# A change to a kernel

A Trainium2 kernel in raw Bass. Each change is traced through the code before it is run; then its result is given, and at the end why.

## The inputs

The reference program's inputs, by name, type and shape:

~~~text
L0_attn_x: float32 [2, 1024, 512]
L0_attn_Wu: float32 [512, 512]
L0_attn_bu: float32 [512]
L0_attn_Wv: float32 [512, 512]
L0_attn_bv: float32 [512]
L0_attn_Wg1: float32 [128, 512]
L0_attn_bg1: float32 [128]
L0_attn_Wg2: float32 [512, 128]
L0_attn_bg2: float32 [512]
L0_attn_conv_w: float32 [512, 1, 3]
L0_attn_conv_b: float32 [512]
L0_ffn_gate_weight: float32 [8, 512]
L0_ffn_wi: float32 [8, 512, 2048]
L0_ffn_wo: float32 [8, 2048, 512]
~~~

## The kernel

This version passes the check below. Parts that the changes do not touch are left out, as marked.

~~~python
from contextlib import ExitStack
import concourse.bass as bass
from concourse import mybir
ALU = mybir.AluOpType
ACT = mybir.ActivationFunctionType
F32 = mybir.dt.float32
F32R = mybir.dt.float32r
BF16 = mybir.dt.bfloat16
I32 = mybir.dt.int32
AX_X = mybir.AxisListType.X
P = 128
BATCH, SEQ, D = 2, 1024, 512
T = BATCH * SEQ
TILES = T // P
DC = D // P
E, INTER = 8, 2048
CAP = 320
SLOTS = E * CAP
# ... lines 19 to 25 stand in the diff
BATCHES = 2
SPLIT = (8, 12)
HALF_B = (12, 14)
VISITED = (2, 6)
MOST = 12
PAIR = 2
PAIRED = TILES // PAIR
RING_T = 8
RING_P = RING_T // PAIR
LT = 4
NW = len(WIDTHS)
# ... lines 37 to 41 left out
PAIRS = INTER // 512
HALF = 256
# ... lines 44 to 49 left out
ICS = HALF // P
# ... lines 51 to 58 left out
def build_kernel(nc, x, wuT, wvT, wg1T, wg2T, small_in, wi, wo, out):
# ... lines 60 to 63 left out
    with ExitStack() as ctx:
        base = (nc.sbuf_base + 31) // 32 * 32
        top = [base]
# ... lines 67 to 73 left out
        def put(name, shape, dt):
            t = at(name, shape, dt, top[0])
            top[0] += size(shape, dt)
            return t
# ... lines 78 to 87 left out
        ones = put("ones", [P, P], BF16)
# ... lines 89 to 92 left out
        fold = put("fold", [P, E], F32)
        mean_w = put("mean_w", [P, P], F32)
        gates = put("gates", [P, DC, STRIP], F32)
        small = put("small", [P, SMALL], F32)
        expo = put("expo", [P, TILES], F32)
        mv = put("mv", [P, TILES, 2], F32)
        var = put("var", [P, TILES], F32)
        neg_mean = put("neg_mean", [P, TILES], F32)
        facts = put("facts", [P, TILES, FACTS], F32)
        rstd, shift = facts[:, :, RSTD], facts[:, :, SHIFT]
# ... lines 103 to 108 stand in the diff
        table = put("table", [P, Q, FACTS], F32)
        away = put("away", [P, Q], F32)
        src = put("src", [P, Q], I32)
        dst = put("dst", [P, Q], I32)
        src_now = put("src_now", [P, 2, CHUNKS], I32)
        dst_now = put("dst_now", [P, 2, CHUNKS], I32)
        facts_now = put("facts_now", [P, 2, CHUNKS, FACTS], F32)
        carry = put("carry", [P, DC], F32)
        stats = put("stats", [P, GROUP, 6], F32)
        row_stats = put("row_stats", [P, TILES, 6], F32)
        one_col = put("one_col", [P, 1], F32)
        shared = top[0]
        raw_wi = [put(f"raw_wi{k}", [P, DC, UNIT], F32) for k in range(2)]
        raw_wo = [put(f"raw_wo{k}", [P, DC, UNIT], F32) for k in range(2)]
        wih = put("wih", [P, 2, DC, HALF], F32R)
        wil = put("wil", [P, 2, DC, HALF], F32R)
        woh = put("woh", [P, 2, ICS, D], F32R)
# ... lines 126 to 133 stand in the diff
        ffn_top = top[0]
        rows = [at(f"rows{k}", [P, CHUNKS, D], F32, a_xt + 20 * KB + k * size([P, CHUNKS, D], F32)) for k in range(2)]
        dn = at("dn", [P, CHUNKS, D], F32, a_xn)
        raw_u = [at(f"raw_u{k}", [P, DC, D], F32, a_xt + 8 * KB * k) for k in range(2)]
        raw_g1 = at("raw_g1", [P, DC, DH], F32, a_xt + 16 * KB)
        raw_g2 = at("raw_g2", [P, D], F32, a_xt + 18 * KB)
        top[0] = shared
        xT = put("xT", [P, DC, SEQ + 2], F32)
        glh = put("glh", [P, 2, DC, GT], F32R)
        a_xTt = top[0]
# ... lines 144 to 166 left out
        acc = [ctx.enter_context(nc.psum_tensor(f"acc{k}", [P, 512], F32)) for k in range(4)]
        psH = [ctx.enter_context(nc.psum_tensor(f"psH{k}", [P, 512], F32)) for k in range(2)]
        psT = [ctx.enter_context(nc.psum_tensor(f"psT{k}", [P, 512], F32)) for k in range(2)]
        ps_logitT = [acc[k][:, 0:PT] for k in (0, 1)]
        ps_logit = [acc[k][:, 0:MOST * E].rearrange("p (t e) -> p t e", e=E) for k in (2, 3)]
        ps_taken = acc[0][:, 0:E]
        ps_rank = [k[:, P:P + MOST * E].rearrange("p (t e) -> p t e", e=E) for k in (acc[2], psH[1])]
        ps_mean = acc[0][:, 0:E]
        ps_table = psH[0][:, 0:Q * FACTS].rearrange("p (f q) -> p q f", q=Q)
        def sem(name):
            return ctx.enter_context(nc.semaphore(name))
        class Layer:
            def __init__(self, n):
# ... lines 180 to 199 left out
                self.dn_done = sem(f"dn_done{n}")
                self.wi_in = [sem(f"wi_in{n}_{k}") for k in range(2)]
                self.wo_in = [sem(f"wo_in{n}_{k}") for k in range(2)]
                self.wi_hi = sem(f"wi_hi{n}")
                self.wi_lo = sem(f"wi_lo{n}")
                self.wo_hi = sem(f"wo_hi{n}")
                self.wo_lo = sem(f"wo_lo{n}")
                self.h_ready = sem(f"h_ready{n}")
                self.gelu_done = sem(f"gelu_done{n}")
                self.ht_hi = sem(f"ht_hi{n}")
# ... lines 210 to 216 stand in the diff
                self.outT_done = sem(f"outT_done{n}")
                self.out_dve = sem(f"out_dve{n}")
                self.kept = sem(f"kept{n}")
                self.res_out = sem(f"res_out{n}")
                self.last_T = sem(f"last_T{n}")
        layers = [Layer(0), Layer(1)]
        x_tile = [sem(f"x_tile{j}") for j in range(GROUP)]
        x_in = [sem(f"x_in{p}") for p in range(GROUP // PAIR, PAIRED)]
        small_loaded = sem("small_loaded")
        w_raw_in = sem("w_raw_in")
# ... lines 227 to 230 left out
        pool_const = sem("pool_const")
        banks_set = sem("banks_set")
# ... lines 233 to 268 left out
        TURNED = (acc[0], acc[1], psH[1], psH[0])
        HELD = [(2, psH[1]), (0, psT[0]), (1, psT[1])]
# ... lines 271 to 284 left out
        def _(sp):
# ... lines 286 to 291 left out
            def load_wi(s, e, u, k):
                sp.dma_start(raw_wi[k][:, :, :],
                             wi[bass.ds(e, 1), :, u * UNIT:(u + 1) * UNIT]
                             .rearrange("a (c p) i -> p (a c) i", p=P)).then_inc(s.wi_in[k], 16)
            def load_wo(s, e, u, k):
                sp.dma_start(raw_wo[k][:, :, :],
                             wo[bass.ds(e, 1), u * UNIT:(u + 1) * UNIT, :]
                             .rearrange("a (c p) d -> p (a c) d", p=P)).then_inc(s.wo_in[k], 16)
            for n, s in enumerate(layers):
# ... lines 301 to 353 left out
        def _(pool):
            pool.memset(ones[:, :], 1.0).then_inc(pool_const, 1)
            pool.memset(ident[:, :], 0.0).then_inc(pool_const, 1)
            pool.memset(tri[:, :], 1.0).then_inc(pool_const, 1)
            pool.memset(mean_w[:, :], 1.0 / D).then_inc(pool_const, 1)
            pool.memset(expo[:, :], -0.5).then_inc(pool_const, 1)
            pool.wait_ge(pool_const, 5)
            pool.affine_select(out=ident[:, :], in_=ident[:, :], compare_op=ALU.not_equal, fill=1.0,
                               base=0, pattern=[[-1, P]], channel_multiplier=1).then_inc(pool_const, 1)
            pool.affine_select(out=tri[:, :], in_=tri[:, :], compare_op=ALU.is_ge, fill=0.0,
                               base=0, pattern=[[1, P]], channel_multiplier=-1).then_inc(pool_const, 1)
            pool.iota(desc[:, :, :], [[0, MOST], [-1, E]], base=E, channel_multiplier=0,
                      allow_small_or_imprecise_dtypes=True).then_inc(pool_const, 1)
            pool.iota(facts[:, :, ROW1], [[P, TILES]], base=1, channel_multiplier=1,
                      allow_small_or_imprecise_dtypes=True).then_inc(pool_const, 1)
            pool.iota(lanes[:, :], [[1, P]], base=1, channel_multiplier=0,
                      allow_small_or_imprecise_dtypes=True).then_inc(pool_const, 1)
            pool.iota(places[:, :], [[1, Q]], base=-Q, channel_multiplier=0,
# ... lines 372 to 379 stand in the diff
                pool.wait_ge(rstd_sem, 2 * g + 1)
                pool.tensor_tensor(shift[:, q], neg_mean[:, q], rstd[:, q], ALU.mult).then_inc(rstd_sem, 1)
            def spread_facts(b, s):
                pool.wait_ge(s.place_done, b + 1)
                q = tiles_of(layers.index(s), b)
                end = HALF_B[layers.index(s)] if b else q.stop
                for t in range(q.start, end, LT):
                    r = slice(t, min(t + LT, end))
                    each = [P, r.stop - r.start, FACTS, Q]
                    pool.tensor_tensor(at_facts[:, r], at_place[:, r, :].unsqueeze(2).to_broadcast(each),
                                       facts[:, r, :].unsqueeze(3).to_broadcast(each),
                                       ALU.mult).then_inc(s.facts_pool, 1)
            def gather(e, a, source, s):
                pool.wait_ge(s.src_set, e + 1)
                if not isinstance(e, int):
                    pool.sem_inc(may_send, 1)
                for k in range(CHUNKS):
                    pool.indirect_dma_start(rows[a][:, k, :], None, source,
                                            bass.IndirectOffsetOnAxis(ap=src_now[:, a, k:k + 1], axis=0)
                                            ).then_inc(gathered[a][k], 16)
            s0 = layers[0]
            for n, s in enumerate(layers):
# ... lines 402 to 422 left out
                def expert(e, a, more, s=s, source=source, target=target):
                    for i, (k, _) in enumerate(HELD):
                        m = ROWS[k]
                        pool.wait_ge(s.out_dve, 3 + 3 * e + i + 1)
                        if not isinstance(e, int):
                            pool.sem_inc(may_send, 1)
                        pool.indirect_dma_start(target[:, :],
                                                bass.IndirectOffsetOnAxis(ap=dst_now[0:m, a, k:k + 1], axis=0),
# ... lines 431 to 433 left out
                        gather(e + 2, a, source, s)
                with pool.Fori(0, E // 2 - 1) as h:
                    for a in range(2):
                        expert(2 * h + a, a, True)
                for a in range(2):
                    expert(E - 2 + a, a, False)
        @block.scalar
        def _(act):
            copy = ACT.Copy
            for j in (1, 3):
# ... lines 444 to 450 stand in the diff
                        ins = act.activation(xn[:, t, :], xt[:, t, :], ACT.Identity,
                                             bias=shift[:, t:t + 1], scale=rstd[:, t:t + 1])
                    ins.then_inc(xn_sem, 1)
                def copy_tiles(p, s=s):
                    if p >= RING_P:
                        act.wait_ge(s.logits_done, p - RING_P + 1)
                    for t in range(PAIR * p, PAIR * p + PAIR):
                        act.wait_ge(s.xT_done, t + 1)
                        act.activation(xTt[:, t % RING_T, :], psT[t % 2][:, :], copy).then_inc(s.xT_copied, 1)
                def copy_logits(p, s=s):
# ... lines 461 to 463 left out
                    act.activation(lgT[:, p % 2, :], ps_logitT[p % 2], copy).then_inc(s.lgT_copied, 1)
# ... lines 465 to 494 left out
                def wi_split(e, step, s=s):
# ... lines 496 to 498 left out
                    act.wait_ge(s.h_ready, ICS * STEPS * e + ICS * (step + 1))
                    act.activation(wih[:, step % 2, :, :],
                                   raw_wi[k][:, :, (step % 2) * HALF:(step % 2 + 1) * HALF],
                                   copy).then_inc(s.wi_hi, 1)
                def wo_split(e, step, s=s):
                    k = (step // 2) % 2
                    if step % 2 == 0:
                        act.wait_ge(s.wo_in[k], 32 * e + 16 * (step // 4 + 1))
                        act.wait_ge(s.mm2a_done, PAIRS * e + step // 2 + 1)
                    else:
                        act.wait_ge(s.acc_done, DC * (PAIRS * e + step // 2 + 1))
                    act.activation(woh[:, step % 2, :, :],
                                   raw_wo[k][:, (step % 2) * ICS:(step % 2 + 1) * ICS, :],
                                   copy).then_inc(s.wo_hi, 1)
                def tokens(e, c, s=s):
                    act.wait_ge(s.tokT_done, DC * e + c + 1)
                    act.activation(dth[:, c, :], TURNED[c][:, 0:CAP], copy).then_inc(s.dt_hi, 1)
                base = 16 * (E // 2) * n
                def norm_rows(e, h, a, k, first=False, s=s, base=base):
                    act.wait_ge(s.now_set, e + 1)
                    act.wait_ge(gathered[a][k], base + 16 * h + 16)
# ... lines 520 to 531 left out
                def gelus(e, step, s=s):
                    act.wait_ge(s.ht_lo, STEPS * e + step + 1)
                    for j in range(ICS):
                        ic = ICS * step + j
                        act.wait_ge(s.h_ready, 2 * ICS + ICS * STEPS * e + ic + 1)
                        act.activation(gel[:, step % 2, j, :], psH[j][:, 0:CAP],
                                       ACT.Gelu).then_inc(s.gelu_done, 1)
                def mixer_weights(i):
                    if i == 0:
                        act.wait_ge(w_raw_in, 64)
                        act.activation(wg1[0][:, :, :], raw_g1[:, :, :], copy).then_inc(g_hi, 1)
                        act.activation(wg2[0][:, :], raw_g2[:, :], copy).then_inc(g_hi, 1)
                    for step in (2 * i, 2 * i + 1):
                        k, c = divmod(step, DC)
                        act.activation((wu, wv)[k][0][:, c, :], raw_u[k][:, c, :], copy).then_inc(uv_hi, 1)
                def expert(h, side, last, s=s):
                    e = 2 * h + side
                    for i in range(PAIRS):
# ... lines 550 to 553 left out
                            wi_split(e, a + 2)
                        gelus(e, b)
                        if not last or b + 2 < STEPS:
                            wi_split(e, b + 2)
                        if not last:
                            for k in ((), (), (0, 1), (2,))[i]:
                                norm_rows(e + 1, h + side, 1 - side, k)
                        if last and s is layers[0]:
                            mixer_weights(i)
                        if not last or a + 2 < STEPS:
# ... lines 564 to 570 stand in the diff
                with act.Fori(0, E // 2 - 1) as h:
                    for a in range(2):
                        expert(h, a, False)
                expert(E // 2 - 1, 0, False)
                expert(E // 2 - 1, 1, True)
                if n == 1:
                    break
                nxt = layers[1]
                def place(g):
                    return 1 + (g % 2) * GT
                def round_xT(g, c):
                    act.activation(xTh[g % 2][:, c, :], xT[:, c, place(g):place(g) + GT], copy).then_inc(n_xTh, 1)
                def take_xT(g):
# ... lines 584 to 589 left out
                    for c in range(DC):
                        act.wait_ge(n_T, DC * g + c + 1)
                        act.activation(xT[:, c, place(g):place(g) + GT], psT[c % 2][:, :], copy).then_inc(n_xT, 1)
# ... lines 593 to 604 left out
                def relu(g):
# ... lines 606 to 608 left out
                    act.activation(hid[:, :], acc[i_h(g) % 4][:, :], ACT.Relu,
                                   bias=small[:, BG10:BG10 + 1]).then_inc(a_h, 1)
                def glob_hi(i):
# ... lines 612 to 615 left out
                    act.activation(glh[:, g % 2, c, :], vg[c % 2][:, :], copy).then_inc(a_glh, 1)
# ... lines 617 to 625 left out
                for g in range(GROUPS):
                    more = g + 1 < GROUPS
                    for c in range(DC):
# ... lines 629 to 632 left out
                        act.activation(gate[:, :], acc[i_gate(g, c) % 4][:, :], ACT.Sigmoid,
# ... lines 634 to 655 left out
        def _(dve):
            seq = [0]
            def then(ins):
                ins.then_inc(dve_seq, 1)
                seq[0] += 1
            def settle():
                dve.wait_ge(dve_seq, seq[0])
            def lo(out, full, hi):
                return dve.tensor_tensor(out, full, hi.bitcast(F32), ALU.subtract)
            def moments(g, var_sem, loaded):
                for j in range(GROUP):
                    if loaded and (j == 0 or loaded[j] is not loaded[j - 1]):
                        dve.wait_ge(loaded[j], 16)
                    then(dve.bn_stats(stats[:, j, :], xt[:, g * GROUP + j, :]))
                spread(g, var_sem)
            def spread(g, var_sem):
                q = slice(g * GROUP, (g + 1) * GROUP)
                settle()
                for j in range(GROUP):
                    then(dve.bn_aggr(mv[:, g * GROUP + j, :], stats[:, j, :]))
                settle()
                then(dve.tensor_scalar(neg_mean[:, q], mv[:, q, 0], -1.0, None, ALU.mult))
                settle()
                dve.tensor_scalar(var[:, q], mv[:, q, 1], EPS, None, ALU.add).then_inc(var_sem, 1)
            def norm_half(rstd_sem, xn0_sem):
                dve.wait_ge(rstd_sem, 1)
                for t in range(GROUP // 2, GROUP):
                    ins = dve.tensor_scalar(xn[:, t, :], xt[:, t, :], mv[:, t, 0:1], rstd[:, t:t + 1],
                                            ALU.subtract, ALU.mult)
                ins.then_inc(xn0_sem, 1)
            def tile_stats(t, loaded=None):
                if loaded:
                    dve.wait_ge(loaded, 16)
                then(dve.bn_stats(row_stats[:, t, :], xt[:, t, :]))
            def batch_moments(b, s):
                q = tiles_of(layers.index(s), b)
                settle()
                for t in range(q.start, q.stop):
                    then(dve.bn_aggr(mv[:, t, :], row_stats[:, t, :]))
                settle()
                then(dve.tensor_scalar(neg_mean[:, q], mv[:, q, 0], -1.0, None, ALU.mult))
                settle()
                dve.tensor_scalar(var[:, q], mv[:, q, 1], EPS, None, ALU.add).then_inc(s.var_done, 1)
            def choose(b, s):
                if b == 0:
                    dve.wait_ge(pool_const, 9)
# ... lines 702 to 706 left out
                then(dve.tensor_reduce(most, logit, AX_X, ALU.max))
                settle()
                then(dve.tensor_tensor(r8[:, q, :], logit, most.unsqueeze(2).to_broadcast(each), ALU.is_equal))
                then(dve.tensor_tensor(sel[:, q], logit, most.unsqueeze(2).to_broadcast(each), ALU.subtract))
                settle()
                then(dve.tensor_tensor(r8[:, q, :], r8[:, q, :], desc[:, 0:m, :], ALU.mult))
                settle()
                then(dve.tensor_reduce(first, r8[:, q, :], AX_X, ALU.max))
                settle()
# ... lines 716 to 718 left out
                dve.tensor_tensor(sel[:, q], sel[:, q], rstd[:, q].unsqueeze(2).to_broadcast(each), ALU.mult
                                  ).then_inc(s.diff_done, 1)
            def place(b, s):
# ... lines 722 to 725 left out
                dve.tensor_tensor(r8[:, q, :], ps_rank[b][:, 0:m, :], ohb[:, q], ALU.mult).then_inc(s.rank_used, 1)
                dve.wait_ge(s.exp_done, b + 1)
                then(dve.tensor_reduce(t8[:, 6, q], sel[:, q], AX_X, ALU.add))
                dve.wait_ge(s.rank_used, b + 1)
                then(dve.tensor_reduce(t8[:, 2, q], r8[:, q, :], AX_X, ALU.add))
                settle()
                then(dve.tensor_scalar(t8[:, 3, q], t8[:, 2, q], P + 0.5, None, ALU.is_gt))
                then(dve.reciprocal(t8[:, 7, q], t8[:, 6, q]))
                settle()
                then(dve.scalar_tensor_tensor(t8[:, 4, q], t8[:, 2, q], 2 * P + 0.5, t8[:, 3, q], ALU.is_gt, ALU.add))
                then(dve.tensor_scalar(facts[:, q, WEIGHT], t8[:, 7, q], 0.5, None, ALU.mult))
                settle()
                then(dve.scalar_tensor_tensor(t8[:, 5, q], t8[:, 4, q], -float(P), t8[:, 2, q], ALU.mult, ALU.add))
                then(dve.scalar_tensor_tensor(t8[:, 8, q], t8[:, 1, q], -float(CHUNKS), t8[:, 4, q], ALU.mult, ALU.add))
                settle()
                if b == 0:
                    dve.wait_ge(pool_const, 12)
# ... lines 743 to 751 left out
            def spread_facts(s):
                dve.wait_ge(s.place_done, BATCHES)
                r = slice(HALF_B[layers.index(s)], TILES)
                each = [P, r.stop - r.start, FACTS, Q]
                dve.tensor_tensor(at_facts[:, r], at_place[:, r, :].unsqueeze(2).to_broadcast(each),
                                  facts[:, r, :].unsqueeze(3).to_broadcast(each), ALU.mult).then_inc(s.facts_dve, 1)
            def pack_counts(s):
                if s is layers[0]:
                    dve.wait_ge(pool_const, 13)
                dve.wait_ge(s.rank_done, BATCHES + 1)
                then(dve.tensor_tensor(over_w[:, :, :], ps_taken.unsqueeze(2).to_broadcast([P, E, NW - 1]),
# ... lines 763 to 768 stand in the diff
                then(dve.tensor_reduce(code1[:, :], code8[:, :], AX_X, ALU.add))
                settle()
                dve.tensor_copy(code[:, :], code1[:, :]).then_inc(s.taken_done, 1)
            def tables(s):
                dve.wait_ge(s.tabled, 1)
                dve.tensor_scalar(src_now[:, 0, :], ps_table[:, 0:CHUNKS, ROW1], -1.0, 0.0, ALU.add, ALU.max
                                  ).then_inc(s.src_set, 1)
                dve.tensor_scalar(src_now[:, 1, :], ps_table[:, CHUNKS:2 * CHUNKS, ROW1], -1.0, 0.0, ALU.add, ALU.max
                                  ).then_inc(s.src_set, 1)
                then(dve.tensor_copy(table[:, :, :], ps_table))
                settle()
                dve.tensor_copy(facts_now[:, 0], table[:, 0:CHUNKS, :]).then_inc(s.now_set, 1)
                pack_counts(s)
                then(dve.tensor_scalar(src[:, :], table[:, :, ROW1], -1.0, 0.0, ALU.add, ALU.max))
                then(dve.scalar_tensor_tensor(away[:, :], table[:, :, ROW1], 1.0, trash[:, :], ALU.subtract, ALU.subtract))
                settle()
                then(dve.scalar_tensor_tensor(away[:, :], table[:, :, ROW1], 0.5, away[:, :], ALU.is_gt, ALU.mult))
                settle()
# ... lines 787 to 794 stand in the diff
            then(dve.memset(gates[:, :, :], 0.0))
            for e in range(E):
                then(dve.memset(digit[:, e:e + 1], float(2 ** (CODE * e))))
            dve.wait_ge(small_loaded, 16)
            settle()
            dve.wait_ge(gates_summed, 1)
            dve.tensor_tensor(gates[:, :, 0:E], small[:, GATE0:BU0].rearrange("p (c e) -> p c e", c=DC),
                              ps_mean.unsqueeze(1).to_broadcast([P, DC, E]), ALU.subtract).then_inc(gates_set, 1)
            then(dve.memset(one_col[:, :], 1.0))
# ... lines 804 to 809 stand in the diff
                                      AX_X, ALU.add).then_inc(fold_set, 1)
                    for t in range(TILES):
                        tile_stats(t, x_tile[t] if t < GROUP else x_in[(t - GROUP) // PAIR])
                        if t == SPLIT[0] - 1:
                            batch_moments(0, s)
                    choose(0, s)
                    batch_moments(1, s)
                    place(0, s)
                    lane(0, s)
                    choose(1, s)
# ... lines 820 to 834 left out
                def wo_split(e, step, s=s):
                    k = (step // 2) % 2
                    dve.wait_ge(s.wo_hi, STEPS * e + step + 1)
                    lo(wol[:, step % 2, :, :], raw_wo[k][:, (step % 2) * ICS:(step % 2 + 1) * ICS, :],
                       woh[:, step % 2, :, :]).then_inc(s.wo_lo, 1)
                def tokens(e, c, s=s):
                    dve.wait_ge(s.dt_hi, DC * e + c + 1)
                    lo(dtl[:, c, :], TURNED[c][:, 0:CAP], dth[:, c, :]).then_inc(s.dt_lo, 1)
                base = 16 * (E // 2) * n
                def stage(e, h, a, sources, s=s, base=base):
                    for k in range(CHUNKS):
# ... lines 846 to 851 stand in the diff
                                        ).then_inc(s.src_set, 1)
                wi_split(0, 0)
                tables(s)
                wi_split(0, 1)
                for c in range(DC):
                    tokens(0, c)
                wo_split(0, 0)
                def hidden_split(e, step, s=s):
                    k = step % 2
                    dve.wait_ge(s.gelu_done, ICS + ICS * (STEPS * e + step + 1))
                    if k == 0:
                        dve.wait_ge(s.mm2a_done, PAIRS * e + step // 2 + 1)
                    else:
                        dve.wait_ge(s.acc_done, DC * (PAIRS * e + step // 2 + 1))
                    dve.tensor_copy(hth[:, k, :, :], gel[:, k, :, :]).then_inc(s.ht_hi, 1)
                    dve.wait_ge(s.ht_hi, STEPS * e + step + 1)
                    lo(htl[:, k, :, :], gel[:, k, :, :], hth[:, k, :, :]).then_inc(s.ht_lo, 1)
# ... lines 869 to 878 left out
                def expert(h, side, last, sources, s=s):
                    e = 2 * h + side
                    for i in range(PAIRS):
                        a, b = 2 * i, 2 * i + 1
                        wo_split(e, b)
                        hidden_split(e, a)
                        if not last or a + 2 < STEPS:
                            wi_split(e, a + 2)
                        hidden_split(e, b)
                        if not last or b + 2 < STEPS:
                            wi_split(e, b + 2)
                        if i == 2 and not last:
                            stage(e, h, side, sources)
                        if last and s is layers[0]:
# ... lines 893 to 898 stand in the diff
                    dve.wait_ge(s.now_set, e + 1)
                    for i, (k, bank) in enumerate(HELD):
                        m = ROWS[k]
                        if last:
                            dve.wait_ge(s.last_T, i + 1)
                        else:
                            dve.wait_ge(s.outT_done, e + 2)
                        out_rows = rows[side][0:m, k, :]
                        dve.scalar_tensor_tensor(out_rows, bank[0:m, :], facts_now[0:m, side, k, WEIGHT:WEIGHT + 1],
                                                 out_rows, ALU.mult, ALU.add).then_inc(s.out_dve, 1)
# ... lines 909 to 939 left out
                def adds(w):
                    dve.wait_ge(p_conv, w + 1)
                    dve.tensor_tensor(xt[:, w, :], psT[w % 2][:, :], xt[:, w, :], ALU.add).then_inc(d_addc, 1)
                    dve.wait_ge(p_uv, w + 1)
                    dve.wait_ge(d_addc, w + 1)
                    dve.tensor_tensor(xt[:, w, :], psH[w % 2][:, :], xt[:, w, :], ALU.add).then_inc(d_addu, 1)
                def chain(g, c):
# ... lines 947 to 951 left out
                    dve.scalar_tensor_tensor(ug[:, :], acc[i_u(g, c) % 4][:, :], small[:, BU0 + c:BU0 + c + 1],
                                             gate[:, :], ALU.add, ALU.mult).then_inc(d_ug, 1)
# ... lines 954 to 957 left out
                    then(dve.tensor_tensor_scan(ug[:, :], one_col[:, :].to_broadcast([P, GT]), ug[:, :],
                                                start, ALU.mult, ALU.add))
# ... lines 960 to 964 left out
                    dve.scalar_tensor_tensor(vg[c % 2][:, :], acc[i_v(g, c) % 4][:, :],
                                             small[:, BV0 + c:BV0 + c + 1],
                                             gate[:, :], ALU.add, ALU.mult).then_inc(d_vg, 1)
                    settle()
                    dve.wait_ge(d_vg, i + 1)
                    if g % 2 == 0:
                        then(dve.tensor_copy(carry[:, c:c + 1], ug[:, GT - 1:GT]))
                    dve.tensor_tensor(vg[c % 2][:, :], vg[c % 2][:, :], ug[:, :], ALU.mult).then_inc(d_glob, 1)
                def tap(g, k):
# ... lines 974 to 978 left out
                    for c in range(DC):
                        dve.wait_ge(d_tap if k else a_conv, DC * g + c + 1)
                        dve.scalar_tensor_tensor(
                            convT(g, c), xT[:, c, q:q + GT],
                            small[:, CW0 + 3 * c + k:CW0 + 3 * c + k + 1], convT(g, c),
                            ALU.mult, ALU.add).then_inc(d_conv if k else d_tap, 1)
# ... lines 985 to 1023 left out
                adds(held + 2)
                next_stats(held + 2)
                adds(held + 3)
                next_stats(held + 3)
                batch_moments(1, nxt)
                lane(2, nxt)
        @block.tensor
        def _(pe):
            def product(out, lhs, rhs, first, last):
                (lh, ll), (rh, rl) = lhs, rhs
# ... lines 1034 to 1044 stand in the diff
                if k >= 2:
                    pe.wait_ge(*turned[k - 2])
                turned.append((freed_by, value))
                return psT[k % 2]
            codes = pe.alloc_register("codes")
            width = pe.alloc_register("width")
            visits = [[], []]
            marks = []
            pe.wait_ge(pool_const, 1)
            def warm(times):
                for _ in range(times):
                    pe.matmul(psT[1][:, :], ones[:, :], ones[:, :].unsqueeze(1).to_broadcast([P, DC, P]),
                              start=True, stop=True)
            warm(WARM)
# ... lines 1059 to 1064 stand in the diff
                ins.then_inc(gates_summed, 1)
            for n, s in enumerate(layers):
                pe.sem_inc(s.h_ready, 2 * ICS)
                pe.sem_inc(s.mm2a_done, 1)
                pe.sem_inc(s.acc_done, DC)
                def turn(p, s=s):
                    for t in range(PAIR * p, PAIR * p + PAIR):
                        if s is layers[1]:
                            pe.wait_ge(d_addu, t + 1)
                        elif t < GROUP:
                            pe.wait_ge(x_tile[t], 16)
                        else:
                            pe.wait_ge(x_in[p - GROUP // PAIR], 16)
                        to = turn_bank(s.xT_copied, t + 1)
                        for c in range(DC):
                            ins = pe.transpose(to[:, c * P:(c + 1) * P], xt[:, t, c * P:(c + 1) * P], ident[:, :])
                        ins.then_inc(s.xT_done, 1)
                def logits(p, s=s):
                    pe.wait_ge(s.xT_copied, PAIR * p + PAIR)
# ... lines 1084 to 1090 stand in the diff
                        pe.wait_ge(s.lgT_copied, p - 1)
                    first = PAIR * p % RING_T
                    for c in range(DC):
                        strip = slice(c * STRIP, (c + 1) * STRIP)
                        ins = pe.matmul(ps_logitT[p % 2][strip, :], gates[:, c, :],
                                        xTt[:, first:first + PAIR, c * P:(c + 1) * P],
                                        start=True, stop=True, tile_position=(0, c * STRIP))
                    ins.then_inc(s.logits_done, 1)
                def folds(p, s=s, n=n):
                    pe.wait_ge(s.lgT_copied, p + 1)
# ... lines 1101 to 1108 left out
                def ranks(b, s=s, n=n):
# ... lines 1110 to 1114 left out
                    for k in range(1, m):
                        ins = pe.matmul(to[:, k:, :], ones[:, :], ohb[:, q.start:q.stop - k, :],
                                        start=False, stop=(k == m - 1))
                    ins.then_inc(s.rank_done, 1)
                def earlier(s=s, n=n):
# ... lines 1120 to 1122 left out
                    for t in range(SPLIT[n]):
                        pe.matmul(ps_rank[1][:, 0:m, :], ones[:, :], ohb[:, t, :].unsqueeze(1).to_broadcast([P, m, E]),
                                  start=(t == 0), stop=False)
                    for t in range(SPLIT[n]):
                        pe.matmul(ps_taken, ones[:, :], ohb[:, t, :], start=(t == 0), stop=False)
                def take_counts(s=s, n=n):
                    for t in range(SPLIT[n], TILES):
                        ins = pe.matmul(ps_taken, ones[:, :], ohb[:, t, :], start=False, stop=(t == TILES - 1))
                    ins.then_inc(s.rank_done, 1)
                def tabulate(first, end, s=s, n=n):
                    for t in range(first, end):
# ... lines 1134 to 1139 left out
                        ins = pe.matmul(psH[0][:, 0:Q * FACTS], at_lane[:, t, :],
# ... lines 1141 to 1144 left out
                def peek(n=n):
                    done = visits[n]
                    if done:
                        w = WIDTHS[len(done) - 1]
# ... lines 1149 to 1175 left out
                tabulate(LT * n, SPLIT[n])
                if n == 0:
                    warm(WARM_LANES)
                tabulate(SPLIT[n], TILES)
                for _ in range(3):
                    peek()
                def turn_tokens(e, c, s=s):
                    for k in range(CHUNKS):
                        q = k * P
                        ins = pe.transpose(TURNED[c][:, q:q + P], dn[:, k, c * P:(c + 1) * P], ident[:, :])
# ... lines 1186 to 1192 stand in the diff
                        pe.wait_ge(s.gelu_done, ICS * (STEPS * e + step) + j + 1)
                        if k == 0 and j == 0:
                            pe.wait_ge(s.dt_lo, DC * e + DC)
                        if k == 0 and j == 1:
                            pe.wait_ge(s.out_dve, 3 * e + 1)
                        for c in range(DC):
                            i = slice(j * P, (j + 1) * P)
                            ins = product(psH[j][:, 0:w], (wih[:, k, c, i], wil[:, k, c, i]),
                                          (dth[:, c, 0:w], dtl[:, c, 0:w]), c == 0, c == DC - 1)
                        ins.then_inc(s.h_ready, 1)
                def mm2(e, step, k, w, s=s):
                    pe.wait_ge(s.wo_lo, STEPS * e + step + 1)
                    pe.wait_ge(s.ht_lo, 2 + STEPS * e + step + 1)
# ... lines 1206 to 1213 stand in the diff
                        ins.then_inc(s.mm2a_done, 1)
# ... lines 1215 to 1221 stand in the diff
                def turn_rest(s=s):
                    k, bank = HELD[0]
                    q, m = k * P, ROWS[k]
                    for c in range(DC):
                        ins = pe.transpose(bank[0:m, c * P:(c + 1) * P], eoT[:, c, q:q + m], ident[:, :])
                    ins.then_inc(s.outT_done, 1)
# ... lines 1228 to 1234 stand in the diff
                            if c == DC - 1:
                                ins.then_inc(s.last_T, 1)
                def expert(e, w, s=s):
                    pe.wait_ge(s.dt_lo, DC * e + 3)
                    clear_acc()
                    turn_rest()
                    with pe.Fori(0, PAIRS) as i:
                        mm1(e, 2 * i, 0, w)
                        mm1(e, 2 * i + 1, 1, w)
                        mm2(e, 2 * i, 0, w)
                        mm2(e, 2 * i + 1, 1, w)
                def dispatch(what, n=n):
                    last = len(WIDTHS) - 1
                    pe.br(f"{what}_test_0_{n}")
                    for k, w in enumerate(WIDTHS):
                        with nc.body(f"{what}_test_{k}_{n}", valid_engines=[pe.engine]):
                            if k < last:
                                pe.br_lt(width, k + 1, on_true=f"{what}_{w}_{n}", on_false=f"{what}_test_{k + 1}_{n}")
                            else:
                                pe.br(f"{what}_{w}_{n}")
                pe.wait_ge(s.taken_done, 1)
                pe.reg_load(codes, code[0:1, 0:1])
                pe.wait_ge(s.wi_lo, 1)
                pe.addr_align(BLOCK, offset=BLOCK - 2, max_nops=0)
                with pe.Fori(0, E) as e:
# ... lines 1260 to 1266 stand in the diff
                    pe.reg_alu(codes, codes, CODE, ALU.logical_shift_right)
                    head = nc.cur_bb
                    dispatch("run")
                    nc.switch_bb(f"join_{n}", parent=head)
                turn_last()
                pe.addr_align(BLOCK, offset=BLOCK - 1, max_nops=0)
                pe.br(f"done_{n}")
                over_bb = nc.cur_bb
                for k, w in enumerate(WIDTHS):
# ... lines 1276 to 1287 left out
                def bank(freed_by, value):
# ... lines 1289 to 1292 left out
                    return acc[u % 4][:, :]
# ... lines 1294 to 1312 left out
                def times_wu(g, j):
# ... lines 1314 to 1320 left out
                    for c in range(DC):
                        ins = product(psH[j % 2][:, :], (glh[:, a, c, q], gll[:, a, c, q]),
                                      (wu[0][:, c, :], wu[1][:, c, :]), c == 0, c == DC - 1)
                    ins.then_inc(p_uv, 1)
                def hidden(g):
                    a = g % 2
                    to = bank(a_h, g + 1)
# ... lines 1328 to 1332 left out
                def projection(g, w, c, freed_by):
                    a = g % 2
                    to = bank(freed_by, DC * g + c + 1)
# ... lines 1336 to 1347 left out
                for g in range(GROUPS):
                    more = g + 1 < GROUPS
                    for c in range(DC):
# ... lines 1351 to 1354 left out
                        to = bank(a_gate, DC * g + c + 1)
# ... lines 1356 to 1435 left out
~~~

## The check

Each version is built for the chip and then run in the instruction-level simulator with its race detector on. The run must end, and the outputs must be finite and agree with the reference within bounds. A version can fail by a data race, a semaphore race, a deadlock, NaN or inf, wrong values, a read of memory that it has not written, or a refusal by the build. The simulator fills memory that was never written with NaN and refuses most reads of bytes that still belong to an earlier tile.

## Change 1, to the kernel above

~~~diff
--- before.py
+++ after.py
@@ -19,7 +19,8 @@
 CHUNKS = 3
 ROWS = [128, 128, 64]
 Q = E * CHUNKS
-WIDTHS = range(240, CAP + 1, 16)
+WIDTHS = (192, 256, 272, 288, 304, 320)
+JOINT = 256
 GROUP = 4
 GROUPS = TILES // GROUP
 GT = GROUP * P
@@ -103,6 +104,9 @@
         over_w = put("over_w", [P, E, NW - 1], F32)
         least = put("least", [P, E, NW - 1], F32)
         digit = put("digit", [P, E], F32)
+        joint = put("joint", [P, E], F32)
+        joint_now = put("joint_now", [P, 2], F32)
+        nil = put("nil", [P, 2], BF16)
         code8 = put("code8", [P, E], F32)
         code1 = put("code1", [P, 1], F32)
         code = put("code", [P, 1], I32)
@@ -126,8 +130,8 @@
         wol = put("wol", [P, 2, ICS, D], F32R)
         a_gel = top[0]
         gel = put("gel", [P, 2, ICS, CAP], F32)
-        hth = put("hth", [P, 2, ICS, CAP], F32R)
-        htl = put("htl", [P, 2, ICS, CAP], F32R)
+        ht = put("ht", [P, 2, ICS, 2, CAP], F32R)
+        hth, htl = ht[:, :, :, 0, :], ht[:, :, :, 1, :]
         dth = put("dth", [P, DC, CAP], F32R)
         dtl = put("dtl", [P, DC, CAP], F32R)
         eoT = put("eoT", [P, DC, CAP], F32)
@@ -210,7 +214,8 @@
                 self.ht_lo = sem(f"ht_lo{n}")
                 self.mm2a_done = sem(f"mm2a_done{n}")
                 self.acc_done = sem(f"acc_done{n}")
-                self.eoT_done = sem(f"eoT_done{n}")
+                self.eoT_sum = sem(f"eoT_sum{n}")
+                self.eoT_copied = sem(f"eoT_copied{n}")
                 self.tokT_done = sem(f"tokT_done{n}")
                 self.dt_hi = sem(f"dt_hi{n}")
                 self.dt_lo = sem(f"dt_lo{n}")
@@ -372,8 +377,9 @@
                       allow_small_or_imprecise_dtypes=True).then_inc(pool_const, 1)
             pool.iota(trash[:, :].rearrange("p (e k) -> p e k", e=E), [[CAP, E], [P, CHUNKS]], base=T,
                       channel_multiplier=1, allow_small_or_imprecise_dtypes=True).then_inc(pool_const, 1)
-            pool.iota(least[:, :, :], [[0, E], [WIDTHS.step, NW - 1]], base=WIDTHS.start, channel_multiplier=0,
-                      allow_small_or_imprecise_dtypes=True).then_inc(pool_const, 1)
+            for k, w in enumerate(WIDTHS[:-1]):
+                ins = pool.memset(least[:, :, k:k + 1], float(w))
+            ins.then_inc(pool_const, 1)
             def power(g, q, var_sem, rstd_sem):
                 pool.wait_ge(var_sem, g + 1)
                 pool.tensor_tensor(rstd[:, q], var[:, q], expo[:, q], ALU.pow).then_inc(rstd_sem, 1)
@@ -444,7 +450,6 @@
                 act.dma_start(xt[:, j, :], x_tiles[:, j, :]).then_inc(x_tile[j], 16)
             for n, s in enumerate(layers):
                 act.sem_inc(s.gelu_done, ICS)
-                act.sem_inc(s.eoT_done, DC)
                 def norm(g, rstd_sem, xn_sem, tiles=GROUP):
                     act.wait_ge(rstd_sem, 2 * (g + 1))
                     for t in range(g * GROUP, g * GROUP + tiles):
@@ -564,7 +569,7 @@
                             wo_split(e, a + 2)
                     for c in range(DC):
                         act.wait_ge(s.acc_done, DC * (PAIRS * e + PAIRS) + c + 1)
-                        act.activation(eoT[:, c, :], acc[c][:, 0:CAP], copy).then_inc(s.eoT_done, 1)
+                        act.activation(eoT[:, c, :], acc[c][:, 0:CAP], copy).then_inc(s.eoT_copied, 1)
                     if not last:
                         for c in range(DC):
                             tokens(e + 1, c)
@@ -763,6 +768,7 @@
                                        least[:, :, :], ALU.is_gt))
                 settle()
                 then(dve.tensor_reduce(code8[:, :], over_w[:, :, :], AX_X, ALU.add))
+                then(dve.tensor_scalar(joint[:, :], ps_taken, JOINT + 0.5, None, ALU.is_lt))
                 settle()
                 then(dve.tensor_tensor(code8[:, :], code8[:, :], digit[:, :], ALU.mult))
                 settle()
@@ -787,8 +793,14 @@
                 then(dve.tensor_tensor(dst[:, :], away[:, :], trash[:, :], ALU.add))
                 settle()
                 then(dve.tensor_copy(dst_now[:, 0, :], dst[:, 0:CHUNKS]))
-                settle()
-            for bank in (*acc[2:], *psH):
+                then(dve.tensor_copy(joint_now[:, 0:1], joint[:, 0:1]))
+                settle()
+            dve.memset(nil[:, :], 0.0)
+            for bank in acc[:2]:
+                dve.memset(bank[:, JOINT:], 0.0).then_inc(banks_set, 1)
+            for bank in acc[2:]:
+                dve.memset(bank[:, :], 0.0)
+            for bank in psH:
                 ins = dve.memset(bank[:, 0:CAP], 0.0)
             ins.then_inc(banks_set, 1)
             then(dve.memset(eoT[:, :, :], 0.0))
@@ -804,6 +816,7 @@
             for n, s in enumerate(layers):
                 dve.sem_inc(s.ht_lo, 2)
                 dve.sem_inc(s.out_dve, 3)
+                dve.sem_inc(s.eoT_sum, DC)
                 if n == 0:
                     dve.wait_ge(pool_const, 8)
                     dve.tensor_reduce(fold[:, :], ident[:, :].rearrange("p (c r) -> p r c", r=STRIP)[:, 0:E, :],
@@ -846,6 +859,7 @@
                         dve.wait_ge(gathered[1 - a][k], base + 16 * h + 16 * a + 16)
                     q = bass.ds(CHUNKS * e + CHUNKS, CHUNKS)
                     dve.tensor_copy(dst_now[:, 1 - a, :], dst[:, q])
+                    dve.tensor_copy(joint_now[:, 1 - a:2 - a], joint[:, bass.ds(e + 1, 1)])
                     dve.tensor_copy(facts_now[:, 1 - a], table[:, q, :]).then_inc(s.now_set, 1)
                     if sources:
                         dve.tensor_copy(src_now[:, a, :], src[:, bass.ds(CHUNKS * e + 2 * CHUNKS, CHUNKS)]
@@ -893,6 +907,11 @@
                             mixer_weights(i)
                         if not last or a + 2 < STEPS:
                             wo_split(e, a + 2)
+                    for c in range(DC):
+                        dve.wait_ge(s.acc_done, DC * (PAIRS * e + PAIRS) + c + 1)
+                        dve.wait_ge(s.eoT_copied, DC * e + c + 1)
+                        dve.scalar_tensor_tensor(eoT[:, c, 0:JOINT], acc[c][:, JOINT:], joint_now[:, side:side + 1],
+                                                 eoT[:, c, 0:JOINT], ALU.mult, ALU.add).then_inc(s.eoT_sum, 1)
                     if not last:
                         for c in range(DC):
                             tokens(e + 1, c)
@@ -1034,11 +1053,15 @@
                 pe.matmul(out, lh, rh, start=first, stop=False)
                 pe.matmul(out, lh, rl, start=False, stop=False)
                 return pe.matmul(out, ll, rh, start=False, stop=last)
-            def onto(out, lhs, rhs):
-                (lh, ll), (rh, rl) = lhs, rhs
-                pe.matmul(out, lh, rh, start=False, stop=False, skip_group_check=True)
-                pe.matmul(out, lh, rl, start=False, stop=False, skip_group_check=True)
-                return pe.matmul(out, ll, rh, start=False, stop=False, skip_group_check=True)
+            def onto(bank, w, lhs, both):
+                lh, ll = lhs
+                if w <= JOINT:
+                    pe.matmul(bank.rearrange("p (r q) -> p r q", r=2)[:, :, 0:w], lh, both[:, :, 0:w],
+                              start=False, stop=False, skip_group_check=True)
+                else:
+                    for r in range(2):
+                        pe.matmul(bank[:, 0:w], lh, both[:, r, 0:w], start=False, stop=False, skip_group_check=True)
+                return pe.matmul(bank[:, 0:w], ll, both[:, 0, 0:w], start=False, stop=False, skip_group_check=True)
             turned = []
             def turn_bank(freed_by, value):
                 k = len(turned)
@@ -1059,6 +1082,7 @@
             pe.wait_ge(pool_const, 8)
             def gate_means():
                 pe.wait_ge(small_loaded, 16)
+                pe.wait_ge(banks_set, 2)
                 for c in range(DC):
                     ins = pe.matmul(ps_mean, mean_w[:, :], small[:, GATE0 + c * E:GATE0 + (c + 1) * E],
                                     start=(c == 0), stop=(c == DC - 1))
@@ -1084,7 +1108,7 @@
                     if p == 0:
                         if s is layers[0]:
                             pe.wait_ge(gates_set, 1)
-                            pe.wait_ge(banks_set, 1)
+                            pe.wait_ge(banks_set, 3)
                         else:
                             pe.wait_ge(d_vg, DC * GROUPS)
                     if p >= 2:
@@ -1186,7 +1210,7 @@
                     ins.then_inc(s.tokT_done, 1)
                 def clear_acc():
                     for c in range(DC):
-                        pe.matmul(acc[c][:, 510:512], ones[:, :], ones[:, 0:2], start=True, stop=True)
+                        pe.matmul(acc[c][:, 510:512], ones[:, :], nil[:, :], start=True, stop=True)
                 def mm1(e, step, k, w, s=s):
                     pe.wait_ge(s.wi_lo, STEPS * e + step + 1)
                     for j in range(ICS):
@@ -1206,8 +1230,7 @@
                     for c in range(DC):
                         for j in range(ICS):
                             d = slice(c * P, (c + 1) * P)
-                            ins = onto(acc[c][:, 0:w], (woh[:, k, j, d], wol[:, k, j, d]),
-                                       (hth[:, k, j, 0:w], htl[:, k, j, 0:w]))
+                            ins = onto(acc[c][:, :], w, (woh[:, k, j, d], wol[:, k, j, d]), ht[:, k, j])
                         if k == 1:
                             ins.then_inc(s.acc_done, 1)
                     if k == 0:
@@ -1215,7 +1238,7 @@
                 def turn_out(e, s=s):
                     pe.wait_ge(s.out_dve, 3 * e)
                     for c in range(DC):
-                        pe.wait_ge(s.eoT_done, DC * e + c + 1)
+                        pe.wait_ge(s.eoT_sum, DC * e + c + 1)
                         for k, bank in HELD[1:]:
                             q, m = k * P, ROWS[k]
                             pe.transpose(bank[0:m, c * P:(c + 1) * P], eoT[:, c, q:q + m], ident[:, :])
@@ -1228,7 +1251,7 @@
                 def turn_last(s=s):
                     pe.wait_ge(s.out_dve, 3 * E)
                     for c in range(DC):
-                        pe.wait_ge(s.eoT_done, DC * E + c + 1)
+                        pe.wait_ge(s.eoT_sum, DC * E + c + 1)
                         for k, bank in HELD:
                             q, m = k * P, ROWS[k]
                             ins = pe.transpose(bank[0:m, c * P:(c + 1) * P], eoT[:, c, q:q + m], ident[:, :])
@@ -1260,7 +1283,7 @@
                     pe.wait_ge(s.dn_done, CHUNKS * e + CHUNKS)
                     for c in range(DC):
                         if c < 2:
-                            pe.wait_ge(s.eoT_done, DC * e + c + 1)
+                            pe.wait_ge(s.eoT_sum, DC * e + c + 1)
                         turn_tokens(e, c)
                     turn_out(e)
                     pe.reg_alu(width, codes, 2 ** CODE - 1, ALU.bitwise_and)
~~~

### Trace

1. The diff in order.
- `WIDTHS` becomes (192, 256, 272, 288, 304, 320), and `JOINT = 256` is new.
- New SBUF tensors: `joint` [P,8] F32, `joint_now` [P,2] F32, `nil` [P,2] BF16.
- `hth`/`htl` become views of one `ht` [P,2,ICS,2,CAP].
- `eoT_done` (ACT) is replaced by `eoT_copied` (ACT) and `eoT_sum` (DVE, seeded with DC).
- `least` is filled by five Pool memsets instead of an iota.
- `joint` is computed in `pack_counts`; `joint_now` is filled in `tables` and `stage`.
- Memsets cover `nil`, the upper halves of acc[0] and acc[1], all of acc[2] and acc[3], and psH. `banks_set` now reaches 3.
- DVE adds the upper half of each acc bank into eoT.
- `onto` writes two halves with one matmul when w <= 256. `clear_acc` multiplies by `nil`.
- PE waits move to `eoT_sum`; `gate_means` waits for `banks_set` 2 and logits for 3.

2. Width codes. The old range gives 240, 256, 272, 288, 304, 320: six values. The new tuple also has six, so NW-1 = 5 and the shape of `least` stands. The loop writes k = 0..4 with 192, 256, 272, 288, 304, and only k = 4 increments `pool_const`, once, as the iota did. Does that increment cover k = 0..3? Each Q7 core finishes its share of one instruction before starting the next, and completion needs all eight cores, so it does. DVE reads after `pool_const` 13. A code is at most 5. Count 192 gives code 0, 193 gives 1 (w = 256), 256 gives 1, 257 gives 2 (w = 272). `joint` is `ps_taken < 256.5`: 1 for 256, 0 for 257. Flag and branch agree on both sides of the edge.

3. `ps_taken` lives in acc[0]. Can PE overwrite it before the new `joint` read? PE executes `pe.wait_ge(s.taken_done, 1)` before the expert loop, and that increment comes on DVE after the `joint` instruction and several `settle()` calls. Closed. The instruction has one PSUM input and an SBUF output, which is legal.

4. `ht` has the size of the two old tensors together, so this merge by itself moves no later addresses. `ht[:, k, j]` is [P,2,CAP]: row 0 is what `hth[:, k, :, :]` writes and row 1 is what `htl` writes. mm2 waits for `ht_lo` at 2+STEPS*e+step+1, incremented by the low write that itself follows `ht_hi`. Both rows are ready for the joined read. Reuse remains gated by `mm2a_done` and `acc_done`.

5. `onto`, w = 192: the output view is [P,2,256][:, :, 0:192], columns 0..191 and 256..447, and the moving operand is [P,2,192], 384 columns. At w = 256 it is 512 columns, exactly one 2 KiB bank and the moving limit. The sum wanted is hh + hl + lh: columns 0:w receive hh and then lh, columns 256:256+w receive hl. For w = 272 the loop puts hh and hl in 0:272, then lh, as before. The products are complete in both forms.

6. Written bits. `clear_acc` uses start=True on columns 510:512, which clears the bank's bits over all four quadrants and then sets those of 510 and 511. With w = 256 the next matmul touches 510 and 511 and therefore accumulates there. Would the old 128.0 be added? `nil` is zero, so those columns hold 0 and the accumulation is right. Elsewhere bits are clear and the first write overwrites. The Trainium skill's PSUM page gives this bank-wide clearing and add-or-overwrite rule.

7. `nil` is written by a DVE memset with no increment of its own. DVE's queue is strict FIFO, and later memsets increment `banks_set`; PE waits for 3 before the first logits, long before `clear_acc`. Increments are one for acc[0], one for acc[1], one for psH[1]: 3, all from DVE. `gate_means` needs 2, reached after acc[0] and acc[1], so its write to acc[0] cannot collide with the memset. Does this form a cycle? DVE waits for `gates_summed` only after all these memsets. No cycle.

8. Unwritten PSUM. DVE now reads acc[c][:, 256:512]. acc[0] and acc[1] are memset there, and acc[2] and acc[3] wholly. Columns 0:256 of acc[0] and acc[1] are filled by `ps_logitT` over four strips of the partitions (PT's line is omitted, but the xTt operand is 2*128 = 256 columns). After that `turn_tokens` writes columns there too. At w = 320, columns 320:512 are finite leftovers multiplied by 0. At w = 192, columns 192:256 and 448:512 are leftovers that go only into slots past the count. In the joined form, eoT columns 256:320 hold low partials, again for slots past a count of at most 256, aimed at trash rows. No NaN enters.

9. Semaphore counts of the sum, DC = 4. At e = 0, `acc_done` is seeded with 4; the last pair brings 4*PAIRS+c+1, which ACT and DVE both await. `eoT_copied` is unseeded: 1..4 for e = 0, and DVE awaits c+1. `eoT_sum` is seeded with 4: 5..8 after e = 0. PE at e = 1 awaits 4+c+1 = 5..8; at e = 3, 13..16; `turn_last` awaits 33..36, and 4+32 = 36. At e = 0 PE needs 1..4, met by the seed. All increments of `eoT_sum` are DVE's.

10. Bank conflicts. ACT reads acc[c]; DVE reads the same bank only after `eoT_copied` for c, while ACT moves to another bank. PE rewrites acc[0] and acc[1] in `turn_tokens` after `eoT_sum` for that c. acc[2] and acc[3] are rewritten in `clear_acc`, after `turn_out` awaited all four sums. The mixer follows `turn_last`, which awaits all four. None meet.

11. eoT itself. ACT writes at e+1 only after `acc_done` of e+1, and PE issued that matmul after the transposes of e; matmuls and transposes complete in program order. DVE's in-place add follows ACT's completed copy. Its operands are one PSUM input, one SBUF input and an SBUF [P,1] scalar.

12. `joint_now` freshness. Expert 0 uses column 0, set in `tables` under `then` and `settle()`. In expert e, `stage` with a = side writes column 1-a from joint[e+1], and expert e+1 reads side = 1-a. For e = 6, `joint[:, 7]` is the last column. Is this read stale? The copy has no increment, but the `facts_now` copy behind it increments `now_set` to e+2; ACT's `norm_rows(e+1)` awaits that, PE awaits `dn_done`, and DVE awaits `acc_done` of those matmuls. The chain orders the read. Overwriting column 1-a follows expert e-1's sums, whose `eoT_sum` PE awaited before the matmuls leading to expert e's hidden splits.

13. Progress. DVE sums before `tokens(e+1, c)`, while ACT copies all four banks before its tokens and needs nothing from DVE's sums to do so. PE's `turn_tokens` awaits `eoT_sum`, then DVE reaches tokens. `outT_done` and `last_T` come after the sums. No cycle shows.

14. Space grows by tens of bytes per partition; the total cannot be formed. The effect of `addr_align` with shifted PE code is not visible, and the omitted lines that use `WIDTHS` or the `hth` names are not judged.

15. Weighing: no fault was found. The riskiest new access is DVE's read of `acc[c][:, JOINT:]` with `joint_now`; it is closed by `dve.wait_ge(s.eoT_copied, DC * e + c + 1)` and by PE's `pe.wait_ge(s.eoT_sum, ...)`, with `nil` closing the value at columns 510:512. The forecast is that the version will pass; the remaining doubt lies in unseen builder rules and omitted lines.

Verdict before the run: it passes the check (chance of passing: 86 in 100).

### Result

The version passed the check.

## Why change 1 passed

A near version failed with a data race:

~~~text
PsumBankConflict: PSUM bank conflict (core 0): PE WRITE(acc0) and the earlier DVE WRITE(acc0) both use PSUM bank 0, partitions 0-31, and nothing orders them: the earlier instruction is DVE instruction #2 and engine PE is only synchronized with DVE instructions through #0.
Prior Instruction I-2338 : DVE Memset out=[dt.float32@acc0_set+256:[[512, 128], [1, 256]]] mode=Const constant=0 
Current Instruction I-4504 :  PE Matmult wait:S[small_loaded]>=16 out=[dt.float32@acc0_set:[[512, 128], [1, 8]]] in=[dt.float32@small_69_set:[[64, 128], [1, 8]], dt.float32@mean_w_67_set:[[128, 128], [1, 128]]] start_tensor_calc=True stop_tensor_calc=False tile_size=(128, 128) tile_position=(0, 0) 
~~~

From that version to this one:

~~~diff
--- before.py
+++ after.py
@@ -798,5 +798,5 @@
             dve.memset(nil[:, :], 0.0)
             for bank in acc[:2]:
-                dve.memset(bank[:, JOINT:], 0.0)
+                dve.memset(bank[:, JOINT:], 0.0).then_inc(banks_set, 1)
             for bank in acc[2:]:
                 dve.memset(bank[:, :], 0.0)
@@ -1083,4 +1083,5 @@
             def gate_means():
                 pe.wait_ge(small_loaded, 16)
+                pe.wait_ge(banks_set, 2)
                 for c in range(DC):
                     ins = pe.matmul(ps_mean, mean_w[:, :], small[:, GATE0 + c * E:GATE0 + (c + 1) * E],
@@ -1108,5 +1109,5 @@
                         if s is layers[0]:
                             pe.wait_ge(gates_set, 1)
-                            pe.wait_ge(banks_set, 1)
+                            pe.wait_ge(banks_set, 3)
                         else:
                             pe.wait_ge(d_vg, DC * GROUPS)
~~~

The easiest place to break is acc[0] during setup. `for bank in acc[:2]:` makes DVE zero columns 256 to 511, while `gate_means` has PE write `ps_mean`, columns 0 to 7. These are disjoint columns of one 2 KiB bank. The PSUM skill page states the rule that decides it: two engines on the same bank and quadrant at once collide, whatever columns they touch.

The near version's message names exactly this pair: the Memset at `acc0_set+256` and the Matmult that waits only on `small_loaded`, with PE synchronized with DVE only through #0. There the memset had no increment, and `gate_means` waited for nothing from DVE.

Here each of the first two memsets does `.then_inc(banks_set, 1)`, and `pe.wait_ge(banks_set, 2)` stands before the matmul. All three increments are DVE's: acc[0], acc[1], then psH[1]. Value 2 therefore follows the acc[0] memset. The logits wait rises from 1 to 3, since 1 would now be met by the acc[0] memset alone, before acc[2], acc[3] and psH are set. In the printed code `pe.wait_ge(gates_set, 1)` just before it also covers them, as DVE makes that increment behind all these memsets, so the new value keeps the meaning of the wait and is not shown to be needed for the pass. DVE waits for `gates_summed` only after these memsets, so no cycle arises. Neither version's chip behaviour was shown: not run.

The trace in hindsight. The forecast was right. Step 7 decided it: it counted three DVE increments, matched `gate_means` to value 2 and the logits to 3, and said that the write to acc[0] "cannot collide with the memset". That is the pair in the near message. The recount agrees: `eoT_sum` ends at 4+32 = 36, the widths number six, and the `least` loop writes five columns. The pass leaves no simulator fault from step 14's doubts about `addr_align` and the omitted users of `WIDTHS` and `hth`. Step 8 leaned on unprinted `PT` and `STRIP`.

To carry over. When a change adds an initialising write to part of a PSUM bank, find every other engine's first access to that whole bank and check its wait. When more increments are put on the same semaphore, recount the value that each existing wait needs.
